# A change to a kernel

A Trainium2 kernel in raw Bass. Each change is traced through the code before it is run; then its result is given, and at the end why.

## The kernel

This version passes the check below. Parts that the changes do not touch are left out, as marked.

~~~python
from contextlib import ExitStack
# ... lines 2 to 7 stand in the diff
AX = mybir.AxisListType
P = 128
UNROLL = 4
WINDOW = 64
# ... lines 12 to 17 stand in the diff
def past(t, n):
    return not isinstance(t, int) or t >= n
def before(t, n):
    return not isinstance(t, int) or t < n
def run_steps(eng, step, total, peel_front, loop_trips):
    first = peel_front * UNROLL
    for t in range(first):
        step(t, t % UNROLL, t // UNROLL)
    with eng.Fori(peel_front, peel_front + loop_trips) as i:
        for s in range(UNROLL):
            step(i * UNROLL + s, s, i)
    for t in range((peel_front + loop_trips) * UNROLL, total):
        step(t, t % UNROLL, t // UNROLL)
def build(nc, x, dst, edges, w1, b1, w2, b2, w3, b3, w_fx, b_fx, w_x, b_x, w_slice, b_slice,
          w_q, w_k, w_v, w_out, b_out, temperature, out):
    N, F = x.shape
    E = edges.shape[0]
    KF = F // P
    H = temperature.shape[1]
    D, G = w_slice.shape
    S = H * G
    PAIRS = S // P
    TILES = -(-N // P)
    NPAD = TILES * P
    LAST_ROWS = N - (TILES - 1) * P
    GROUPS = -(-E // GROUP)
    LAST_EDGES = E - (GROUPS - 1) * GROUP
    LAST_PARTS = LAST_EDGES // ROWS_PER_PART
    CHUNKS = -(-GROUPS // CHUNK_GROUPS)
    CHUNK_EDGES = CHUNK_GROUPS * GROUP
    FULL_CHUNKS = E // CHUNK_EDGES
    TAIL_GROUPS = GROUPS - FULL_CHUNKS * CHUNK_GROUPS
    EDGE_TRIPS = FULL_CHUNKS // UNROLL
# ... lines 51 to 58 left out
    MLP_CHUNKS = (TILES - 1) // 4
    with ExitStack() as ctx:
        def sb(name, shape, dt=F32):
            return ctx.enter_context(nc.sbuf_tensor(name, shape, dt))
        def sem(name):
            return ctx.enter_context(nc.semaphore(name))
        x_sb = sb("x_sb", [P, TILES, F])
        big = sb("big", [P, KF * AGG + KF * NPAD])
        agg = big[:, 0:KF * AGG].rearrange("p (h n) -> p h n", h=KF)
        h1x = big[:, KF * AGG:].rearrange("p (h n) -> p h n", h=KF)
        sw_t = big[:, 0:PAIRS * NPAD].rearrange("p (j n) -> p j n", j=PAIRS)
# ... lines 70 to 83 stand in the diff
        def part(start, size):
            return ring_mem[:, start:start + size]
        h1_t = part(0, 1024).rearrange("p (m n) -> p m n", m=KF)
        h2_t = part(1024, 1024).rearrange("p (m n) -> p m n", m=KF)
# ... lines 88 to 90 left out
        bfx_bc = part(4352, 256).rearrange("p (j c) -> p j c", j=PAIRS)
        wq_sb = part(4608, 64)
        wk_sb = part(4672, 64)
        wv2_sb = part(4736, 128)
# ... lines 95 to 100 stand in the diff
        norm = part(7936, 4)
        rnorm = part(7940, 4)
        att_mx = part(7944, 8)
# ... lines 104 to 107 left out
        k_t = part(5888, 512)
        v_blk = part(6400, 512).rearrange("p (j n) -> p j n", j=PAIRS)
        att = part(6912, 512)
# ... lines 111 to 128 stand in the diff
        rel = sb("rel", [P, CHUNKS * CHUNK_GROUPS, ROWS_PER_PART])
        base_i = xn[:, 2:4, :].rearrange("p b f -> p (b f)").bitcast(I32)
        base_col = sb("base_col", [P, GTILES])
# ... lines 132 to 148 left out
        mx = sb("mx", [P, UNROLL, H])
# ... lines 150 to 156 left out
        g_win = part(3612, 2)
        ps = ctx.enter_context(nc.psum_tensor("ps", [P, 8, 512], F32))
        dst_in = sem("dst_in")
# ... lines 160 to 166 stand in the diff
        dst_clear = sem("dst_clear")
        consts = sem("consts")
        x_clear = sem("x_clear")
        blk_clear = sem("blk_clear")
# ... lines 171 to 176 stand in the diff
        bn_done = sem("bn_done")
        mv1_ready = sem("mv1_ready")
        var1_ready = sem("var1_ready")
        rstd1_ready = sem("rstd1_ready")
        xn1_ready = sem("xn1_ready")
        ln_tp = sem("ln_tp")
        ln_t_ready = sem("ln_t_ready")
# ... lines 184 to 189 stand in the diff
        gen_v = sem("gen_v")
        gen_hot = sem("gen_hot")
# ... lines 192 to 204 left out
        rstd2_ready = sem("rstd2_ready")
# ... lines 206 to 208 left out
        logits_ready = sem("logits_ready")
        biased = sem("biased")
        max_ready = sem("max_ready")
        shifted = sem("shifted")
        exp_ready = sem("exp_ready")
# ... lines 214 to 219 stand in the diff
        sw_sum_clear = sem("sw_sum_clear")
        att_v = sem("att_v")
        att_t = sem("att_t")
# ... lines 223 to 226 left out
        y_psum = sem("y_psum")
# ... lines 228 to 234 stand in the diff
        def _(sp):
            full = FULL_GTILES * P * GROUP
            sp.dma_start(dst_i[:, 0:FULL_GTILES, :],
                         dst[0:full].rearrange("(t p e) -> p t e", p=P, e=GROUP)).then_inc(dst_in, 16)
            sp.wait_ge(dst_clear, 1)
# ... lines 240 to 247 left out
            def chunk(c, s, i):
                if past(c, UNROLL):
                    sp.wait_ge(sums_ready, c - UNROLL + 1)
                if before(c, FULL_CHUNKS):
                    sp.dma_start(ring[:, s].rearrange("p g k f -> p g (k f)"),
                                 edges[bass.ds(c * CHUNK_EDGES, CHUNK_EDGES), :].rearrange(
                                     "(g p k) f -> p g (k f)", p=P, k=ROWS_PER_PART)).then_inc(edge_in[s], 16)
                else:
                    e0 = FULL_CHUNKS * CHUNK_EDGES
                    e1 = (GROUPS - 1) * GROUP
                    sp.dma_start(ring[:, s, 0:TAIL_GROUPS - 1].rearrange("p g k f -> p g (k f)"),
                                 edges[e0:e1, :].rearrange("(g p k) f -> p g (k f)", p=P,
                                                           k=ROWS_PER_PART)).then_inc(edge_in[s], 16)
                    sp.dma_start(ring[0:LAST_PARTS, s, TAIL_GROUPS - 1].rearrange("p k f -> p (k f)"),
                                 edges[e1:E, :].rearrange("(p k) f -> p (k f)",
                                                          k=ROWS_PER_PART)).then_inc(edge_in[s], 16)
                if s == 0 and before(c, FULL_CHUNKS - 1):
                    if past(c, UNROLL):
                        sp.wait_ge(x_in, i * 16)
                    sp.dma_start(tiles_of(i * 2, 2),
                                 x[bass.ds(i * (2 * P), 2 * P), :].rearrange("(t p) f -> p t f", p=P)
                                 ).then_inc(x_in, 16)
            run_steps(sp, chunk, CHUNKS, 1, EDGE_TRIPS - 1)
            sp.wait_ge(x_clear, 1)
            sp.dma_start(x_sb[0:LAST_ROWS, TILES - 1, :], x[(TILES - 1) * P:N, :]).then_inc(x_tail_in, 16)
            sp.wait_ge(edges_done, 1)
            far = sp.value_load(far_i[0:1, 0:1], min_val=0, max_val=1)
            def reload(g, parts):
                sp.wait_ge(gen_group, g + 1)
                rows = bass.ds(g * GROUP, parts * ROWS_PER_PART)
                sp.dma_start(ring[0:parts, 0, 0].rearrange("p k f -> p (k f)"),
                             edges[rows, :].rearrange("(p k) f -> p (k f)", k=ROWS_PER_PART)).then_inc(gen_e_in, 16)
                sp.dma_start(g_dst[0:parts, :],
                             dst[rows].rearrange("(p k) -> p k", k=ROWS_PER_PART)).then_inc(gen_d_in, 16)
            with sp.If(far > 0):
                with sp.Fori(0, GROUPS - 1) as g:
# ... lines 284 to 291 stand in the diff
            bfx = b_fx.rearrange("(j h c) -> h j c", h=2, c=D)
            for hh in range(2):
                sp.dma_start(bfx_bc[hh * G:(hh + 1) * G], bfx[hh:hh + 1].broadcast_to([G, PAIRS, D])
                             ).then_inc(late_in, 16)
                sp.dma_start(wv2_sb[0:D, hh * D:(hh + 1) * D], w_v).then_inc(late_in, 16)
            sp.dma_start(wq_sb[0:D, :], w_q).then_inc(late_in, 16)
            sp.dma_start(wk_sb[0:D, :], w_k).then_inc(late_in, 16)
            def store(t, s, i):
                if s % 2 == 1:
                    sp.wait_ge(y_ready, t + 1)
                    sp.dma_start(out[bass.ds((t - 1) * P, 2 * P), :].rearrange("(t p) f -> p t f", p=P),
                                 o_sb[:, s - 1:s + 1, :]).then_inc(y_out[s // 2], 16)
                elif isinstance(t, int) and t == TILES - 1:
                    sp.wait_ge(y_ready, TILES)
                    sp.dma_start(out[t * P:N, :], o_sb[0:LAST_ROWS, s, :]).then_inc(y_out[0], 16)
            run_steps(sp, store, TILES, 0, MLP_CHUNKS)
            sp.wait_ge(y_out[0], 16 * (MLP_CHUNKS + 1))
            sp.wait_ge(y_out[1], 16 * MLP_CHUNKS)
        @block.gpsimd
        def _(pool):
            pool.memset(dst_i[:, FULL_GTILES, :], 0).then_inc(dst_clear, 1)
            pool.memset(ident[:, :], 0.0).then_inc(consts, 1)
            pool.wait_ge(consts, 1)
            pool.affine_select(out=ident[:, :], in_=ident[:, :], compare_op=ALU.not_equal, fill=1.0, base=0,
# ... lines 316 to 322 stand in the diff
            pool.iota(row_no[:, :], [[0, 1]], base=0, channel_multiplier=1,
                      allow_small_or_imprecise_dtypes=True).then_inc(consts, 1)
            pool.memset(agg[:, 1, :], 0.0).then_inc(agg_clear, 1)
            pool.memset(x_sb[:, TILES - 1, :], 0.0).then_inc(x_clear, 1)
            pool.wait_ge(consts, 7)
            def rstd(mv, dest, n, ready, tiles_ready, step_sem, done, count):
                pool.wait_ge(ready, tiles_ready)
# ... lines 330 to 371 stand in the diff
                pool.tensor_tensor(xo[:, s, :], x_sb[:, bass.ds(t, 1), :].rearrange("p a f -> p (a f)"),
                                   bout_bc, ALU.add).then_inc(xo_ready, 1)
# ... lines 374 to 392 stand in the diff
                               ACT.Copy).then_inc(ln_t_ready, 1)
                act.wait_ge(h1x_psum, i + 1)
                for m in range(KF):
                    act.activation(h1x[:, m, bass.ds(i * 2 * P, n * P)], ps[:, 5, m * 256:m * 256 + n * P],
                                   ACT.Identity, bias=b1_sb[:, m:m + 1]).then_inc(h1x_ready, 1)
# ... lines 398 to 400 left out
            def relus(i, cols):
                act.wait_ge(h1_sum, i + 1)
                act.activation(h1_t[:, :, 0:cols], h1_t[:, :, 0:cols], ACT.Relu).then_inc(h1_ready, 1)
# ... lines 404 to 409 left out
            relus(MLP_CHUNKS, P)
            def copy_xn_t(t, b):
                act.wait_ge(tp_ready, t + 1)
# ... lines 413 to 432 stand in the diff
            act.wait_ge(att_v, 13)
            act.activation(att[0:G, :], att[0:G, :], ACT.Exp).then_inc(att_a, 1)
            def stage_step(t, s, i):
                if past(t, UNROLL):
                    act.wait_ge(y_psum, t - UNROLL + 1)
                act.activation(stage[:, s, :].rearrange("p (j n) -> p j n", j=PAIRS),
                               sw_t[:, :, bass.ds(t * P, P)], ACT.Copy).then_inc(staged, 1)
            act.wait_ge(att_t, 8)
            run_steps(act, stage_step, TILES, 1, MLP_CHUNKS - 1)
        @block.vector
        def _(dve):
            done = [0]
            def then(ins):
                ins.then_inc(prep_v, 1)
                done[0] += 1
                return done[0]
# ... lines 449 to 463 left out
            dve.wait_ge(prep_t, 2)
            then(dve.tensor_copy(base_i[0:1, :], ps[0:1, 5, :]))
            dve.wait_ge(prep_v, then(dve.tensor_reduce(far_col[0:1, 0:1], ps[0:1, 4, 0:P], AX.X, ALU.max)))
            table = then(dve.tensor_scalar(far_i[0:1, 0:1], far_col[0:1, 0:1], float(WINDOW), None, ALU.is_ge))
            dve.wait_ge(prep_v, table)
            dve.wait_ge(agg_clear, 2)
            dve.wait_ge(consts, 7)
# ... lines 471 to 480 stand in the diff
                                 ).then_inc(bn_done, 1)
# ... lines 482 to 485 left out
            def norm_rows(i, n):
                dve.wait_ge(rstd1_ready, i + 1)
                for a in range(n):
                    dve.tensor_scalar(xn[:, a, :], x_sb[:, bass.ds(i * 2 + a, 1), :].rearrange("p a f -> p (a f)"),
                                      mv1[:, a, 0:1], rstd1[:, a:a + 1], ALU.subtract, ALU.mult).then_inc(xn1_ready, 1)
            def chunk(c, s, i):
                if s == 0:
# ... lines 493 to 531 stand in the diff
            dve.wait_ge(groups_added, CREDIT + GROUPS)
            dve.drain().then_inc(edges_done, 1)
            far = dve.value_load(far_i[0:1, 0:1], min_val=0, max_val=1)
            with dve.If(far > 0):
                for n in range(512 // WINDOW):
                    dve.tensor_scalar(g_iota[:, n * WINDOW:(n + 1) * WINDOW], iota_w[:, :], float(n * WINDOW), None,
                                      ALU.add).then_inc(gen_v, 1)
# ... lines 539 to 566 left out
            dve.drain().then_inc(edges_done, 1)
            def add_h1(i, cols):
                dve.wait_ge(l1_psum, i + 1)
                dve.tensor_tensor(h1_t[:, :, 0:cols], ps[:, 0:2, 0:cols], h1x[:, :, bass.ds(i * 4 * P, cols)],
                                  ALU.add).then_inc(h1_sum, 1)
# ... lines 572 to 577 stand in the diff
                                  ALU.add).then_inc(x2_ready, 1)
# ... lines 579 to 585 left out
                for a in range(n):
# ... lines 587 to 620 stand in the diff
                    dve.wait_ge(total_ready, t)
                    dve.reciprocal(rc[:, r, :], sm[:, r, :]).then_inc(recip_ready, 1)
                    dve.wait_ge(recip_ready, t)
                    if isinstance(t, int) and t == TILES:
                        dve.tensor_scalar(rc[:, r, :], rc[:, r, :], row_ok[:, 0:1], None, ALU.mult).then_inc(recip_ready, 1)
# ... lines 626 to 636 stand in the diff
                n_att[0] += 1
                return n_att[0]
            dve.wait_ge(sw_tp, TILES)
            att_step(dve.tensor_copy(s_t, ps[:, 4:6, :]))
            dve.wait_ge(att_t, 1)
# ... lines 642 to 650 left out
            for hh in range(2):
                rows = slice(hh * G, (hh + 1) * G)
# ... lines 653 to 661 left out
            for hh in range(2):
                rows = slice(hh * D, (hh + 1) * D)
# ... lines 664 to 670 left out
            dve.wait_ge(att_t, 6)
# ... lines 672 to 678 left out
            dve.wait_ge(att_t, 7)
            ap = ps[:, 6, 0:PAIRS * G].rearrange("p (j g) -> p j g", j=PAIRS)
            for hh in range(2):
# ... lines 682 to 688 stand in the diff
                if past(t, UNROLL):
                    dve.wait_ge(y_out[s // 2], i * 16)
                dve.tensor_tensor(o_sb[:, s, :], ps[:, s, 0:F], xo[:, s, :], ALU.add).then_inc(y_ready, 1)
            run_steps(dve, finish, TILES, 1, MLP_CHUNKS - 1)
        @block.tensor
        def _(pe):
            mm = nc.tensor.matmul
            tr = nc.tensor.transpose
            pe.wait_ge(consts, 7)
            pe.wait_ge(prep_v, 7)
            for k in range(ROWS_PER_PART):
                for t in range(GTILES):
                    src = rel_g[:, t, :].rearrange("p (e k) -> p k e", k=ROWS_PER_PART)[:, k, :]
                    last = tr(ps[:, 6 + k, t * P:(t + 1) * P], src, ident[:, :])
            last.then_inc(prep_t, 1)
            pe.wait_ge(prep_v, 9)
# ... lines 705 to 726 stand in the diff
                    pe.wait_ge(edge_in[s], i * 16 + 32)
                pe.wait_ge(groups_added, c * CHUNK_GROUPS + (CREDIT - (UNROLL - 1) * CHUNK_GROUPS))
# ... lines 729 to 740 stand in the diff
                        ln_transposes(i, 2)
                    if s == 3:
                        first_layer_x(i, 2)
            def ln_transposes(i, n):
                pe.wait_ge(xn1_ready, i * 2 + n)
                for a in range(n):
                    for k in range(KF):
                        last = tr(ps[:, 4, k * 256 + a * P:k * 256 + (a + 1) * P], xn[:, a, k * P:(k + 1) * P],
                                  ident[:, :])
                last.then_inc(ln_tp, 1)
            def first_layer_x(i, n):
# ... lines 752 to 758 stand in the diff
            ln_transposes(EDGE_TRIPS, 1)
            first_layer_x(EDGE_TRIPS, 1)
            pe.wait_ge(edges_done, 1)
# ... lines 762 to 771 left out
            with pe.If(far > 0):
                with pe.Fori(0, GROUPS - 1) as g:
                    far_group(g, P)
                far_group(GROUPS - 1, LAST_PARTS)
            pe.wait_ge(edges_done, 2)
# ... lines 777 to 783 stand in the diff
                pe.wait_ge(h1_ready, i + 1)
# ... lines 785 to 789 left out
            def layer3(i, n):
# ... lines 791 to 793 left out
                for a in range(n):
                    for k in range(KF):
                        last = mm(ps[:, 4 + a // 2, (a % 2) * F:(a % 2 + 1) * F],
# ... lines 797 to 813 stand in the diff
            def tp_rows(t, s):
                pe.wait_ge(xn2_ready, t + 1)
                for k in range(KF):
# ... lines 817 to 824 stand in the diff
                        pe.wait_ge(biased, t - 1)
                    for k in range(KF):
# ... lines 827 to 845 stand in the diff
            last.then_inc(att_t, 1)
# ... lines 847 to 852 left out
            last.then_inc(att_t, 1)
# ... lines 854 to 905 left out
~~~

## The check

Each version is built for the chip and then run in the instruction-level simulator with its race detector on. The run must end, and the outputs must be finite and agree with the reference within bounds. A version can fail by a data race, a semaphore race, a deadlock, NaN or inf, wrong values, a read of memory that it has not written, or a refusal by the build. The simulator fills memory that was never written with NaN and refuses most reads of bytes that still belong to an earlier tile. The race detector takes semaphore waits and drains, with what follows from them, as order. Queue order serves between TensorE's matmuls and transposes, except in the row-tile case below; on another engine it does not order a compute instruction's write after an earlier compute instruction's read, whatever the distance. It also counts as data races, when nothing orders them, two engines on one PSUM bank and 32-partition quadrant, reads included; two matmuls from different row tiles of one tiling mode into one bank and quadrant; and two Pool instructions in which different Q7 cores both read or both write the same 16 partitions, the cores being counted from each operand's start partition. A wait on an engine's compute instruction covers its earlier compute instructions. Most reads of SBUF or PSUM bytes last written under another tensor's name are refused, padding included.

## Change 1, to the kernel above

~~~diff
--- before.py
+++ after.py
@@ -2,6 +2,7 @@
 import concourse.bass as bass
 from concourse import mybir
 F32 = mybir.dt.float32
+BF16 = mybir.dt.bfloat16
 I32 = mybir.dt.int32
 ALU = mybir.AluOpType
 ACT = mybir.ActivationFunctionType
@@ -12,6 +13,8 @@
 ROWS_PER_PART = 2
 GROUP = P * ROWS_PER_PART
 CHUNK_GROUPS = 4
+SPLIT = 2
+WHOLE = CHUNK_GROUPS - SPLIT
 EPS_LN = 1e-5
 EPS_NORM = 1e-5
 CREDIT = 16
@@ -70,14 +73,6 @@
         tmp = big[:, KF * AGG:]
         dst_f = tmp[:, 0:1024].rearrange("p (t e) -> p t e", t=GTILES)
         rel_g = tmp[:, 1024:2048].rearrange("p (t e) -> p t e", t=GTILES)
-        wx = tmp[:, 2048:3072].rearrange("p (k n) -> p k n", k=KF)
-        wx_t = tmp[:, 3072:4096].rearrange("p (k j n) -> p k j n", k=KF, j=PAIRS)
-        bx_rep = tmp[:, 4096:4608].rearrange("p (j n) -> p j n", j=PAIRS)
-        blk_s = tmp[:, 4608:4736]
-        bx_col = tmp[:, 4736:4740]
-        bsl_bc = tmp[:, 4740:4804]
-        temp_bc = tmp[:, 4804:4812]
-        inv_temp = tmp[:, 4812:4820]
         dst_i = tmp[:, 5000:6024].bitcast(I32).rearrange("p (t e) -> p t e", t=GTILES)
         ring_mem = sb("ring_mem", [P, UNROLL * CHUNK_GROUPS * ROWS_PER_PART * F])
         ring = ring_mem[:, :].rearrange("p (s g k f) -> p s g k f", s=UNROLL, g=CHUNK_GROUPS, k=ROWS_PER_PART)
@@ -95,6 +90,7 @@
         sw_sum = part(4864, 512)
         soft = part(5376, 2048).rearrange("p (b n) -> p b n", b=UNROLL)
         xn_t = part(7424, 512).rearrange("p (b k n) -> p b k n", b=2, k=KF)
+        b3_bc = sw_sum[:, 0:F]
         s_t = part(0, 1024).rearrange("p (k n) -> p k n", k=KF)
         tok = part(1024, 256).rearrange("p (j c) -> p j c", j=PAIRS)
         nb = part(1280, 256).rearrange("p (j c) -> p j c", j=PAIRS)
@@ -111,18 +107,33 @@
         a_blk = part(7424, 512).rearrange("p (j n) -> p j n", j=PAIRS)
         stage = soft
         o_sb = h1_t.rearrange("p m n -> p (m n)").rearrange("p (b f) -> p b f", b=UNROLL)
-        onehot = sb("onehot", [P, 2, CHUNK_GROUPS * ROWS_PER_PART, WINDOW])
-        vw = onehot[:, :, :, :].rearrange("p b g w -> p (b g w)").rearrange("p (j n) -> p j n", j=PAIRS)
+        SPL = SPLIT * ROWS_PER_PART
+        HOT = WHOLE * ROWS_PER_PART
+        hot_f = sb("hot_f", [P, 2, HOT, WINDOW])
+        hot_b = sb("hot_b", [P, 2, SPL, WINDOW], BF16)
+        split_mem = sb("split_mem", [P, 3072])
+        rest = split_mem[:, 0:2048].rearrange("p (b k f) -> p b k f", b=2, k=SPL)
+        low = split_mem[:, 2048:3072].bitcast(BF16).rearrange("p (b k f) -> p b k f", b=2, k=SPL)
+        wc = split_mem[:, 0:1024].rearrange("p (k n) -> p k n", k=KF)
+        c_bc = split_mem[:, 1024:1536]
+        w1b_sb = split_mem[:, 1536:2048].rearrange("p (k n) -> p k n", k=KF)
+        m_blk = split_mem[:, 2048:3072].rearrange("p (j n) -> p j n", j=PAIRS)
+        w2_sb = part(5376, 512).rearrange("p (k n) -> p k n", k=KF)
+        w3_sb = part(5888, 512).rearrange("p (k n) -> p k n", k=KF)
         xn = sb("xn", [P, UNROLL, F])
         xo = xn
+        vw = xn[:, :, :]
         ln_t = sb("ln_t", [P, KF, 2 * P])
-        m_blk = sb("m_blk", [P, PAIRS, F])
-        w1_sb = m_blk[:, :, :]
-        w2_sb = part(5376, 512).rearrange("p (k n) -> p k n", k=KF)
-        w3_sb = part(5888, 512).rearrange("p (k n) -> p k n", k=KF)
-        wc = sb("wc", [P, KF, S])
-        c_bc = sb("c_bc", [P, S])
-        b3_bc = sb("b3_bc", [P, F])
+        w1a_sb = sb("w1a_sb", [P, KF, F])
+        wx = xn[:, :, :].rearrange("p b f -> p (b f)").rearrange("p (k n) -> p k n", k=KF)
+        wx_t = part(6400, 1024).rearrange("p (k j n) -> p k j n", k=KF, j=PAIRS)
+        bx_rep = part(7424, 512).rearrange("p (j n) -> p j n", j=PAIRS)
+        tmp2 = ln_t[:, :, :].rearrange("p k n -> p (k n)")
+        blk_s = tmp2[:, 0:128]
+        bx_col = tmp2[:, 128:132]
+        bsl_bc = tmp2[:, 132:196]
+        temp_bc = tmp2[:, 196:204]
+        inv_temp = tmp2[:, 204:212]
         ident = sb("ident", [P, P])
         ones = sb("ones", [P, 1])
         iota_w = sb("iota_w", [P, WINDOW])
@@ -160,7 +171,7 @@
         edge_in = [sem(f"edge_in{s}") for s in range(UNROLL)]
         x_in = sem("x_in")
         x_tail_in = sem("x_tail_in")
-        prep_in = sem("prep_in")
+        fold_in = sem("fold_in")
         mlp_in = sem("mlp_in")
         w23_in = sem("w23_in")
         late_in = sem("late_in")
@@ -171,6 +182,11 @@
         agg_clear = sem("agg_clear")
         prep_v = sem("prep_v")
         prep_t = sem("prep_t")
+        fold_v = sem("fold_v")
+        fold_t = sem("fold_t")
+        w1b_in = sem("w1b_in")
+        rest_ready = sem("rest_ready")
+        low_ready = sem("low_ready")
         hot_ready = sem("hot_ready")
         sums_ready = sem("sums_ready")
         groups_added = sem("groups_added")
@@ -184,6 +200,7 @@
         h1x_psum = sem("h1x_psum")
         h1x_ready = sem("h1x_ready")
         xb3_ready = sem("xb3_ready")
+        b3_in = sem("b3_in")
         edges_done = sem("edges_done")
         gen_e_in = sem("gen_e_in")
         gen_d_in = sem("gen_d_in")
@@ -214,6 +231,7 @@
         total_ready = sem("total_ready")
         recip_ready = sem("recip_ready")
         sw_ready = sem("sw_ready")
+        xn_used = sem("xn_used")
         sw_tp = sem("sw_tp")
         sw_t_ready = sem("sw_t_ready")
         sw_summed = sem("sw_summed")
@@ -228,7 +246,8 @@
         y_ready = sem("y_ready")
         y_out = [sem(f"y_out{q}") for q in range(2)]
         block = ctx.enter_context(nc.Block())
-        HOT = CHUNK_GROUPS * ROWS_PER_PART
+        def upper(v):
+            return v.bitcast(BF16)[:, 1::2]
         def tiles_of(t0, n):
             return x_sb[:, bass.ds(t0, n), :]
         @block.sync
@@ -284,8 +303,19 @@
                     reload(g, P)
                 reload(GROUPS - 1, LAST_PARTS)
             sp.wait_ge(edges_done, 2)
+            sp.dma_start(w1b_sb, w1[F:2 * F, :].rearrange("(k p) n -> p k n", p=P)).then_inc(w1b_in, 16)
+            sp.dma_start(b3_bc, b3.rearrange("(a n) -> a n", a=1).broadcast_to([P, F])).then_inc(b3_in, 16)
             sp.dma_start(w2_sb, w2.rearrange("(k p) n -> p k n", p=P)).then_inc(w23_in, 16)
             sp.dma_start(w3_sb, w3.rearrange("(k p) n -> p k n", p=P)).then_inc(w23_in, 16)
+            sp.wait_ge(h1x_ready, 2 * (EDGE_TRIPS + 1))
+            sp.dma_start(wx, w_x.rearrange("(k p) n -> p k n", p=P)).then_inc(fold_in, 16)
+            sp.dma_start(bx_col, b_x.rearrange("(j p) -> p j", p=P), allow_slow_non_contiguous=True).then_inc(fold_in, 16)
+            sp.dma_start(bsl_bc, b_slice.rearrange("(a g) -> a g", a=1).broadcast_to([P, G])).then_inc(fold_in, 16)
+            sp.dma_start(temp_bc, temperature.rearrange("a h b c -> a (h b c)").broadcast_to([P, H])
+                         ).then_inc(fold_in, 16)
+            sp.wait_ge(blk_clear, 1)
+            for hh in range(2):
+                sp.dma_start(blk_s[hh * D:(hh + 1) * D, hh * G:(hh + 1) * G], w_slice).then_inc(fold_in, 16)
             sp.dma_start(wfx_sb, w_fx.rearrange("(k p) n -> p k n", p=P)).then_inc(late_in, 16)
             sp.dma_start(wout_sb, w_out.rearrange("(j p) n -> p j n", p=P)).then_inc(late_in, 16)
             sp.dma_start(bout_bc, b_out.rearrange("(a n) -> a n", a=1).broadcast_to([P, F])).then_inc(late_in, 16)
@@ -316,7 +346,6 @@
                                pattern=[[-1, P]], channel_multiplier=1).then_inc(consts, 1)
             pool.iota(iota_w[:, :], [[1, WINDOW]], base=0, channel_multiplier=0,
                       allow_small_or_imprecise_dtypes=True).then_inc(consts, 1)
-            pool.memset(blk_s, 0.0).then_inc(blk_clear, 1)
             pool.memset(half[:, :], -0.5).then_inc(consts, 1)
             pool.memset(eps[:, :], EPS_LN).then_inc(consts, 1)
             pool.memset(ones[:, :], 1.0).then_inc(consts, 1)
@@ -330,42 +359,67 @@
                 pool.tensor_tensor(var_e[:, 0:n], mv, eps[:, 0:n], ALU.add).then_inc(step_sem, 1)
                 pool.wait_ge(step_sem, count)
                 pool.tensor_tensor(dest, var_e[:, 0:n], half[:, 0:n], ALU.pow).then_inc(done, 1)
-            pool.wait_ge(mlp_in, 16 * 4)
             def ln_pair(i, n):
                 rstd(mv1[:, 0:n, 1], rstd1[:, 0:n], n, mv1_ready, i * 2 + n, var1_ready, rstd1_ready, i + 1)
-                pool.wait_ge(xn1_ready, i * 2 + n)
-                pool.tensor_tensor(tiles_of(i * 2, n), tiles_of(i * 2, n),
-                                   b3_bc[:, :].unsqueeze(1).broadcast_to([P, n, F]), ALU.add).then_inc(xb3_ready, 1)
-            with pool.Fori(0, EDGE_TRIPS) as i:
-                ln_pair(i, 2)
+            def low_part(c, b, parts, rows):
+                pool.wait_ge(rest_ready, c + 1)
+                if past(c, 2):
+                    pool.wait_ge(sums_ready, c - 1)
+                v = rest[0:parts, b, 0:rows, :].rearrange("p k f -> p (k f)")
+                pool.tensor_tensor(low[0:parts, b, 0:rows, :].rearrange("p k f -> p (k f)"), v, upper(v),
+                                   ALU.subtract).then_inc(low_ready, 1)
+            def chunk(c, s, i):
+                if before(c, FULL_CHUNKS - 2):
+                    low_part(c + 2, s % 2, P, SPL)
+                elif c == FULL_CHUNKS - 2:
+                    low_part(c + 2, s % 2, LAST_PARTS, (TAIL_GROUPS - WHOLE) * ROWS_PER_PART)
+                if s == 0 and before(c, FULL_CHUNKS - 1):
+                    ln_pair(i, 2)
+            low_part(0, 0, P, SPL)
+            low_part(1, 1, P, SPL)
+            run_steps(pool, chunk, CHUNKS, 0, EDGE_TRIPS - 1)
             ln_pair(EDGE_TRIPS, 1)
+            pool.wait_ge(h1x_ready, 2 * (EDGE_TRIPS + 1))
+            pool.memset(blk_s, 0.0).then_inc(blk_clear, 1)
+            pool.wait_ge(edges_done, 2)
+            pool.wait_ge(b3_in, 16)
+            def add_b3(i, n):
+                pool.tensor_tensor(tiles_of(i * 4, n), tiles_of(i * 4, n),
+                                   b3_bc.unsqueeze(1).broadcast_to([P, n, F]), ALU.add).then_inc(xb3_ready, 1)
             def rstd_chunk(i, n):
                 rstd(mv4[:, 0:n, 1], rstd2[:, bass.ds(i * 4, n)], n, mv2_ready, i * 4 + n, var2_ready,
                      rstd2_ready, i + 1)
+            add_b3(0, 4)
+            add_b3(1, 4)
             rstd_chunk(0, 4)
-            with pool.Fori(1, MLP_CHUNKS) as i:
+            with pool.Fori(1, MLP_CHUNKS - 1) as i:
+                add_b3(i + 1, 4)
                 pool.wait_ge(rstd2_ready, i)
                 rstd_chunk(i, 4)
+            add_b3(MLP_CHUNKS, 1)
+            pool.wait_ge(rstd2_ready, MLP_CHUNKS - 1)
+            rstd_chunk(MLP_CHUNKS - 1, 4)
             pool.wait_ge(rstd2_ready, MLP_CHUNKS)
             rstd_chunk(MLP_CHUNKS, 1)
-            pool.wait_ge(edges_done, 2)
+            pool.wait_ge(xb3_ready, MLP_CHUNKS + 1)
             pool.memset(sw_sum, 0.0).then_inc(sw_summed, 1)
             def soft_step(t, s, i):
+                if past(t, 1) and before(t, TILES + 1):
+                    pool.wait_ge(sw_ready, t)
+                    pool.wait_ge(sw_summed, t)
+                    pool.tensor_tensor(sw_sum, sw_sum, soft[:, (s - 1) % UNROLL, :], ALU.add).then_inc(sw_summed, 1)
                 if before(t, TILES):
                     pool.wait_ge(max_ready, t + 1)
                     v = soft[:, s, :].rearrange("p (h g) -> p h g", h=H)
                     pool.tensor_tensor(v, v, mx[:, s, :].unsqueeze(2).broadcast_to([P, H, G]),
                                        ALU.subtract).then_inc(shifted, 1)
-                if past(t, 1):
-                    pool.wait_ge(sw_ready, t)
-                    pool.wait_ge(sw_summed, t)
-                    pool.tensor_tensor(sw_sum, sw_sum, soft[:, (s - 1) % UNROLL, :], ALU.add).then_inc(sw_summed, 1)
             run_steps(pool, soft_step, TILES + 1, 1, (TILES - 1) // UNROLL - 1)
             pool.wait_ge(sw_tp, TILES)
             pool.wait_ge(sw_summed, TILES + 1)
             pool.memset(v_blk, 0.0).then_inc(att_clear, 1)
             pool.memset(a_blk, 0.0).then_inc(att_clear, 1)
             pool.wait_ge(late_in, 16 * 9)
+            pool.wait_ge(att_t, 8)
             def residual(t, s, i):
                 if past(t, UNROLL):
                     pool.wait_ge(y_ready, t - UNROLL + 1)
@@ -374,19 +428,10 @@
             run_steps(pool, residual, TILES, 1, MLP_CHUNKS - 1)
         @block.scalar
         def _(act):
-            act.dma_start(wx, w_x.rearrange("(k p) n -> p k n", p=P)).then_inc(prep_in, 16)
-            act.dma_start(bx_col, b_x.rearrange("(j p) -> p j", p=P), allow_slow_non_contiguous=True).then_inc(prep_in, 16)
-            act.dma_start(bsl_bc, b_slice.rearrange("(a g) -> a g", a=1).broadcast_to([P, G])).then_inc(prep_in, 16)
-            act.dma_start(temp_bc, temperature.rearrange("a h b c -> a (h b c)").broadcast_to([P, H])
-                          ).then_inc(prep_in, 16)
-            act.dma_start(w1_sb, w1.rearrange("(k p) n -> p k n", p=P)).then_inc(mlp_in, 16)
+            act.dma_start(w1a_sb[:, :, :], w1[0:F, :].rearrange("(k p) n -> p k n", p=P)).then_inc(mlp_in, 16)
             act.dma_start(b1_sb[:, :], b1.rearrange("(m p) -> p m", p=P), allow_slow_non_contiguous=True).then_inc(mlp_in, 16)
             act.dma_start(b2_sb[:, :], b2.rearrange("(m p) -> p m", p=P), allow_slow_non_contiguous=True).then_inc(mlp_in, 16)
-            act.dma_start(b3_bc[:, :], b3.rearrange("(a n) -> a n", a=1).broadcast_to([P, F])).then_inc(mlp_in, 16)
-            act.wait_ge(blk_clear, 1)
-            for hh in range(2):
-                act.dma_start(blk_s[hh * D:(hh + 1) * D, hh * G:(hh + 1) * G], w_slice).then_inc(prep_in, 16)
-            act.wait_ge(mlp_in, 16 * 4)
+            act.wait_ge(mlp_in, 16 * 3)
             def ln_pair(i, n):
                 act.wait_ge(ln_tp, i + 1)
                 act.activation(ln_t[:, :, 0:n * P], ps[:, 4, :].rearrange("p (k c) -> p k c", k=KF)[:, :, 0:n * P],
@@ -413,20 +458,20 @@
                 act.activation(xn_t[:, b], ps[:, 2 + b, 0:2 * P].rearrange("p (k n) -> p k n", k=KF),
                                ACT.Copy).then_inc(xn_t_ready, 1)
             def soft_step(t, s, i):
+                if past(t, 3):
+                    act.wait_ge(sw_tp, t - 2)
+                    act.activation(sw_t[:, :, bass.ds((t - 3) * P, P)],
+                                   ps[:, 6 + (s - 3) % 2, :].rearrange("p (j n) -> p j n", j=PAIRS),
+                                   ACT.Copy).then_inc(sw_t_ready, 1)
                 if before(t, TILES - 1):
                     if past(t, 1):
                         act.wait_ge(logits_ready, t)
                     copy_xn_t(t + 1, (s + 1) % 2)
-                if past(t, 2):
-                    act.wait_ge(sw_tp, t - 1)
-                    act.activation(sw_t[:, :, bass.ds((t - 2) * P, P)],
-                                   ps[:, 6 + s % 2, :].rearrange("p (j n) -> p j n", j=PAIRS),
-                                   ACT.Copy).then_inc(sw_t_ready, 1)
                 if before(t, TILES):
                     act.wait_ge(shifted, t + 1)
                     act.activation(soft[:, s, :], soft[:, s, :], ACT.Exp).then_inc(exp_ready, 1)
             copy_xn_t(0, 0)
-            run_steps(act, soft_step, TILES + 2, 1, (TILES - 1) // UNROLL - 1)
+            run_steps(act, soft_step, TILES + 3, 2, (TILES - 1) // UNROLL - 2)
             act.wait_ge(att_clear, 1)
             act.wait_ge(att_t, 4)
             act.activation(q_t[0:D, :], ps[0:D, 0, :], ACT.Copy, scale=SCALE).then_inc(att_a, 1)
@@ -471,10 +516,22 @@
             dve.tensor_scalar(row_ok[:, :], row_no[:, :], float(LAST_ROWS), None, ALU.is_lt).then_inc(groups_added, CREDIT)
             base_regs = [dve.alloc_register(f"base{n}") for n in range(UNROLL * CHUNK_GROUPS)]
             base_of = [None] * len(base_regs)
-            def build_hot(c, b):
-                dve.tensor_tensor(onehot[:, b], iota_w[:, :].unsqueeze(1).broadcast_to([P, HOT, WINDOW]),
-                                  rel[:, bass.ds(c * CHUNK_GROUPS, CHUNK_GROUPS), :].rearrange("p g k -> p (g k)")
-                                  .unsqueeze(2).broadcast_to([P, HOT, WINDOW]), ALU.is_equal).then_inc(hot_ready, 1)
+            def one_hot(dest, c, first, n, done):
+                where = rel[:, bass.ds(c * CHUNK_GROUPS + first, n), :].rearrange("p g k -> p (g k)")
+                shape = [P, n * ROWS_PER_PART, WINDOW]
+                dve.tensor_tensor(dest, iota_w[:, :].unsqueeze(1).broadcast_to(shape),
+                                  where.unsqueeze(2).broadcast_to(shape), ALU.is_equal).then_inc(done, 1)
+            def hot_whole(c, b):
+                one_hot(hot_f[:, b], c, 0, WHOLE, hot_ready)
+            def hot_parts(c, b):
+                one_hot(hot_b[:, b], c, WHOLE, SPLIT, hot_ready)
+            def c_buf(s):
+                return s % 2
+            def split_rest(c, s, i, parts, rows, loads):
+                dve.wait_ge(edge_in[s], i * 16 + loads * 16)
+                v = ring[0:parts, s, WHOLE:, :, :].rearrange("p g k f -> p (g k f)")[:, 0:rows * F]
+                dve.tensor_tensor(rest[0:parts, c_buf(s), 0:rows, :].rearrange("p k f -> p (k f)"), v, upper(v),
+                                  ALU.subtract).then_inc(rest_ready, 1)
             def norm_stats(i, n):
                 for a in range(n):
                     dve.bn_stats(bn6[:, a, :], x_sb[:, bass.ds(i * 2 + a, 1), :].rearrange("p a f -> p (a f)")
@@ -493,39 +550,35 @@
                     dve.load(base_regs, base_i[0:1, bass.ds(i * (UNROLL * CHUNK_GROUPS), UNROLL * CHUNK_GROUPS)])
                     for n, r in enumerate(base_regs):
                         base_of[n] = dve.snap(r, min_val=0, max_val=N)
-                if before(c, CHUNKS - 1):
-                    build_hot(c + 1, (s + 1) % 2)
                 dve.wait_ge(sums_ready, c + 1)
+                ahead = []
+                if before(c, FULL_CHUNKS - 2):
+                    trip = i if s < 2 else i + 1
+                    ahead.append(lambda: split_rest(c + 2, (s + 2) % UNROLL, trip, P, SPL, 1))
+                elif c == FULL_CHUNKS - 2:
+                    ahead.append(lambda: split_rest(c + 2, (s + 2) % UNROLL, (c + 2) // UNROLL, LAST_PARTS,
+                                                    (TAIL_GROUPS - WHOLE) * ROWS_PER_PART, 2))
+                if before(c, CHUNKS - 2):
+                    ahead.append(lambda: hot_whole(c + 2, s % 2))
+                    ahead.append(lambda: hot_parts(c + 2, s % 2))
                 for g in range(CHUNK_GROUPS if before(c, FULL_CHUNKS) else TAIL_GROUPS):
                     dve.wait_ge(groups_added, c * CHUNK_GROUPS + (CREDIT + g))
                     win = agg[:, :, bass.ds(base_of[s * CHUNK_GROUPS + g], WINDOW)]
                     dve.tensor_tensor(win, win, ps[:, s, g * P:(g + 1) * P].rearrange("p (h n) -> p h n", h=KF),
                                       ALU.add).then_inc(groups_added, 1)
+                    if ahead:
+                        ahead.pop(0)()
                 if before(c, FULL_CHUNKS - 1):
                     if s == 0:
                         dve.wait_ge(x_in, i * 16 + 16)
                         norm_stats(i, 2)
                     if s == 1:
                         norm_rows(i, 2)
-            build_hot(0, 0)
-            dve.wait_ge(prep_in, 16 * 6)
-            dve.wait_ge(prep_v, then(dve.tensor_scalar(inv_temp, temp_bc, 0.1, 5.0, ALU.max, ALU.min)))
-            then(dve.reciprocal(inv_temp, inv_temp))
-            fold = then(dve.tensor_copy(bx_rep, bx_col.unsqueeze(2).broadcast_to([P, PAIRS, P])))
-            dve.wait_ge(prep_t, 3)
-            for k in range(KF):
-                n = then(dve.tensor_copy(wx_t[:, k].rearrange("p j n -> p (j n)"), ps[:, 6 + k, :]))
-            dve.wait_ge(prep_t, 4)
-            dve.wait_ge(prep_v, n)
-            inv_all = inv_temp.unsqueeze(2).broadcast_to([P, H, G])
-            def heads(v):
-                return v.rearrange("p (h g) -> p h g", h=H)
-            for k in range(KF):
-                then(dve.tensor_tensor(heads(wc[:, k, :]), heads(ps[:, 6 + k, :]), inv_all, ALU.mult))
-            dve.wait_ge(prep_v, then(dve.tensor_tensor(heads(c_bc[:, :]), heads(ps[:, 5, :]),
-                                                       bsl_bc.unsqueeze(1).broadcast_to([P, H, G]), ALU.add)))
-            dve.wait_ge(prep_v, then(dve.tensor_tensor(heads(c_bc[:, :]), heads(c_bc[:, :]), inv_all, ALU.mult)))
-            run_steps(dve, chunk, CHUNKS, 0, EDGE_TRIPS)
+            for c in range(2):
+                hot_whole(c, c)
+                split_rest(c, c, 0, P, SPL, 1)
+                hot_parts(c, c)
+            run_steps(dve, chunk, CHUNKS, 0, EDGE_TRIPS - 1)
             dve.wait_ge(x_tail_in, 16)
             norm_stats(EDGE_TRIPS, 1)
             norm_rows(EDGE_TRIPS, 1)
@@ -572,6 +625,7 @@
             def residual(i, n):
                 if past(i, 1):
                     dve.wait_ge(var2_ready, i)
+                dve.wait_ge(xb3_ready, i + 1)
                 dve.wait_ge(l3_psum, i + 1)
                 rows = tiles_of(i * 4, n)
                 dve.tensor_tensor(rows, rows, ps[:, 4:6, :].rearrange("p b (t f) -> p (b t) f", f=F)[:, 0:n, :],
@@ -587,34 +641,49 @@
                     dve.bn_aggr(mv4[:, a, :], bn6[:, a, :]).then_inc(mv2_ready, 1)
                 dve.wait_ge(mv2_ready, i * 4 + n)
                 dve.tensor_copy(mean2[:, bass.ds(i * 4, n)], mv4[:, 0:n, 0]).then_inc(mean2_ready, 1)
+            def heads(v):
+                return v.rearrange("p (h g) -> p h g", h=H)
+            folded = [0]
+            def fold_step(ins):
+                ins.then_inc(fold_v, 1)
+                folded[0] += 1
+                return folded[0]
             dve.wait_ge(h1x_ready, 2 * (EDGE_TRIPS + 1))
-            dve.wait_ge(xb3_ready, EDGE_TRIPS + 1)
             add_h1(0, 4 * P)
+            dve.wait_ge(fold_in, 16 * 6)
+            dve.wait_ge(fold_v, fold_step(dve.tensor_scalar(inv_temp, temp_bc, 0.1, 5.0, ALU.max, ALU.min)))
+            fold_step(dve.reciprocal(inv_temp, inv_temp))
+            fold_step(dve.tensor_copy(bx_rep, bx_col.unsqueeze(2).broadcast_to([P, PAIRS, P])))
             add_h1(1, 4 * P)
             residual(0, 4)
+            dve.wait_ge(fold_t, 1)
+            for k in range(KF):
+                fold_step(dve.tensor_copy(wx_t[:, k].rearrange("p j n -> p (j n)"), ps[:, 6 + k, :]))
             with dve.Fori(1, MLP_CHUNKS - 1) as i:
                 add_h1(i + 1, 4 * P)
                 residual(i, 4)
+            inv_all = inv_temp.unsqueeze(2).broadcast_to([P, H, G])
+            dve.wait_ge(fold_t, 2)
+            for k in range(KF):
+                fold_step(dve.tensor_tensor(heads(wc[:, k, :]), heads(ps[:, 6 + k, :]), inv_all, ALU.mult))
             add_h1(MLP_CHUNKS, P)
             residual(MLP_CHUNKS - 1, 4)
+            dve.wait_ge(fold_t, 3)
+            dve.wait_ge(fold_v, fold_step(dve.tensor_tensor(heads(c_bc), heads(ps[:, 6, :]),
+                                                            bsl_bc.unsqueeze(1).broadcast_to([P, H, G]), ALU.add)))
+            dve.wait_ge(fold_v, fold_step(dve.tensor_tensor(heads(c_bc), heads(c_bc), inv_all, ALU.mult)))
             residual(MLP_CHUNKS, 1)
             dve.wait_ge(rstd2_ready, MLP_CHUNKS + 1)
             def normalise(t, s):
                 if past(t, UNROLL):
-                    dve.wait_ge(sw_tp, t - UNROLL + 1)
+                    dve.wait_ge(xn_used, t - UNROLL + 1)
                 dve.tensor_scalar(xn[:, s, :], x_sb[:, bass.ds(t, 1), :].rearrange("p a f -> p (a f)"),
                                   mean2[:, bass.ds(t, 1)], rstd2[:, bass.ds(t, 1)], ALU.subtract, ALU.mult
                                   ).then_inc(xn2_ready, 1)
             def soft_step(t, s, i):
-                if before(t, TILES):
-                    dve.wait_ge(logits_ready, t + 1)
-                    if past(t, UNROLL):
-                        dve.wait_ge(sw_tp, t - UNROLL + 1)
-                        dve.wait_ge(sw_summed, t - UNROLL + 2)
-                    dve.tensor_tensor(soft[:, s, :], ps[:, s % 2, :], c_bc[:, :], ALU.add).then_inc(biased, 1)
-                    dve.wait_ge(biased, t + 1)
-                    dve.tensor_reduce(mx[:, s, :], heads(soft[:, s, :]), AX.X, ALU.max).then_inc(max_ready, 1)
-                if past(t, 1) and before(t, TILES + 1):
+                if before(t, TILES - 1):
+                    normalise(t + 1, (s + 1) % UNROLL)
+                if past(t, 1):
                     r = (s - 1) % UNROLL
                     dve.wait_ge(exp_ready, t)
                     dve.tensor_reduce(sm[:, r, :], heads(soft[:, r, :]), AX.X, ALU.add).then_inc(total_ready, 1)
@@ -626,11 +695,17 @@
                         dve.wait_ge(recip_ready, t + 1)
                     dve.tensor_tensor(heads(soft[:, r, :]), heads(soft[:, r, :]),
                                       rc[:, r, :].unsqueeze(2).broadcast_to([P, H, G]), ALU.mult).then_inc(sw_ready, 1)
-                if before(t, TILES - 2):
-                    normalise(t + 2, (s + 2) % UNROLL)
+                if before(t, TILES):
+                    dve.wait_ge(logits_ready, t + 1)
+                    if past(t, UNROLL):
+                        dve.wait_ge(sw_tp, t - UNROLL + 1)
+                        dve.wait_ge(sw_summed, t - UNROLL + 2)
+                    dve.tensor_tensor(soft[:, s, :], ps[:, s % 2, :], c_bc, ALU.add).then_inc(biased, 1)
+                    dve.wait_ge(biased, t + 1)
+                    dve.tensor_reduce(mx[:, s, :], heads(soft[:, s, :]), AX.X, ALU.max).then_inc(max_ready, 1)
+            dve.wait_ge(fold_t, 3)
             normalise(0, 0)
-            normalise(1, 1)
-            run_steps(dve, soft_step, TILES + 1, 1, (TILES - 1) // UNROLL - 2)
+            run_steps(dve, soft_step, TILES + 1, 1, (TILES - 1) // UNROLL - 1)
             n_att = [0]
             def att_step(ins):
                 ins.then_inc(att_v, 1)
@@ -682,7 +757,7 @@
                 rows = slice(hh * G, (hh + 1) * G)
                 att_step(dve.tensor_copy(a_blk[rows, :, hh * G:(hh + 1) * G], ap[rows]))
             dve.wait_ge(att_t, 8)
-            att_step(dve.tensor_copy(m_blk[:, :, :], ps[:, 4:6, :].rearrange("p b (j f) -> p (b j) f", f=F)))
+            att_step(dve.tensor_copy(m_blk, ps[:, 4:6, :].rearrange("p b (j f) -> p (b j) f", f=F)))
             def finish(t, s, i):
                 dve.wait_ge(y_psum, t + 1)
                 dve.wait_ge(xo_ready, t + 1)
@@ -705,22 +780,10 @@
             for t in range(GTILES):
                 tr(ps[0:1, 5, t * P:(t + 1) * P], base_col[:, t:t + 1], ident[:, :])
             tr(ps[0:1, 4, 0:P], far_one[:, 0:1], ident[:, :]).then_inc(prep_t, 1)
-            pe.wait_ge(prep_in, 16 * 6)
-            pe.wait_ge(prep_v, 23)
-            for k in range(KF):
-                for j in range(PAIRS):
-                    last = tr(ps[:, 6 + k, j * P:(j + 1) * P], wx[:, k, j * P:(j + 1) * P], ident[:, :])
-            last.then_inc(prep_t, 1)
-            pe.wait_ge(prep_v, 25)
-            for j in range(PAIRS):
-                for k in range(KF):
-                    mm(ps[:, 6 + k, j * P:(j + 1) * P], lhsT=wx_t[:, k, j, :], rhs=blk_s, start=True, stop=True)
-                last = mm(ps[:, 5, j * P:(j + 1) * P], lhsT=bx_rep[:, j, :], rhs=blk_s, start=True, stop=True)
-            last.then_inc(prep_t, 1)
-            pe.wait_ge(prep_v, 29)
-            pe.wait_ge(mlp_in, 16 * 4)
+            pe.wait_ge(prep_v, 19)
+            pe.wait_ge(mlp_in, 16 * 3)
             def chunk(c, s, i):
-                pe.wait_ge(hot_ready, c + 1)
+                pe.wait_ge(hot_ready, c * 2 + 2)
                 if before(c, FULL_CHUNKS):
                     pe.wait_ge(edge_in[s], i * 16 + 16)
                 else:
@@ -729,12 +792,24 @@
                 groups = CHUNK_GROUPS if before(c, FULL_CHUNKS) else TAIL_GROUPS
                 for g in range(groups):
                     parts = P if before(c, FULL_CHUNKS) or g < groups - 1 else LAST_PARTS
+                    if g == WHOLE:
+                        pe.wait_ge(low_ready, c + 1)
                     for h in range(KF):
-                        for k in range(ROWS_PER_PART):
-                            last = mm(ps[:, s, g * P + h * WINDOW:g * P + (h + 1) * WINDOW],
-                                      lhsT=ring[0:parts, s, g, k, h * P:(h + 1) * P],
-                                      rhs=onehot[0:parts, s % 2, g * ROWS_PER_PART + k, :],
-                                      start=(k == 0), stop=(k == ROWS_PER_PART - 1))
+                        cols = slice(h * P, (h + 1) * P)
+                        terms = []
+                        if g < WHOLE:
+                            for k in range(ROWS_PER_PART):
+                                terms.append((ring[0:parts, s, g, k, cols],
+                                              hot_f[0:parts, s % 2, g * ROWS_PER_PART + k, :]))
+                        else:
+                            for k in range(ROWS_PER_PART):
+                                n = (g - WHOLE) * ROWS_PER_PART + k
+                                for v in (upper(ring[0:parts, s, g, k, cols]), upper(rest[0:parts, s % 2, n, cols]),
+                                          low[0:parts, s % 2, n, cols]):
+                                    terms.append((v, hot_b[0:parts, s % 2, n, :]))
+                        for n, (v, hot) in enumerate(terms):
+                            last = mm(ps[:, s, g * P + h * WINDOW:g * P + (h + 1) * WINDOW], lhsT=v, rhs=hot,
+                                      start=(n == 0), stop=(n == len(terms) - 1))
                 last.then_inc(sums_ready, 1)
                 if before(c, FULL_CHUNKS - 1):
                     if s == 2:
@@ -752,7 +827,7 @@
                 pe.wait_ge(ln_t_ready, i + 1)
                 for m in range(KF):
                     for k in range(KF):
-                        last = mm(ps[:, 5, m * 256:m * 256 + n * P], lhsT=w1_sb[:, k, m * P:(m + 1) * P],
+                        last = mm(ps[:, 5, m * 256:m * 256 + n * P], lhsT=w1a_sb[:, k, m * P:(m + 1) * P],
                                   rhs=ln_t[:, k, 0:n * P], start=(k == 0), stop=(k == KF - 1))
                 last.then_inc(h1x_psum, 1)
             run_steps(pe, chunk, CHUNKS, 0, EDGE_TRIPS)
@@ -777,7 +852,7 @@
             def layer1(i, cols):
                 for m in range(KF):
                     for k in range(KF):
-                        last = mm(ps[:, m, 0:cols], lhsT=w1_sb[:, KF + k, m * P:(m + 1) * P],
+                        last = mm(ps[:, m, 0:cols], lhsT=w1b_sb[:, k, m * P:(m + 1) * P],
                                   rhs=agg[:, k, bass.ds(i * 4 * P, cols)], start=(k == 0), stop=(k == KF - 1))
                 last.then_inc(l1_psum, 1)
             def layer2(i, cols):
@@ -797,17 +872,32 @@
                                   lhsT=h2_t[:, k, a * P:(a + 1) * P], rhs=w3_sb[:, k, :],
                                   start=(k == 0), stop=(k == KF - 1))
                 last.then_inc(l3_psum, 1)
+            pe.wait_ge(w1b_in, 16)
             layer1(0, 4 * P)
             pe.wait_ge(w23_in, 32)
             layer2(0, 4 * P)
             layer1(1, 4 * P)
             layer3(0, 4)
+            pe.wait_ge(fold_in, 16 * 6)
+            for k in range(KF):
+                for j in range(PAIRS):
+                    last = tr(ps[:, 6 + k, j * P:(j + 1) * P], wx[:, k, j * P:(j + 1) * P], ident[:, :])
+            last.then_inc(fold_t, 1)
             with pe.Fori(1, MLP_CHUNKS - 1) as i:
                 layer2(i, 4 * P)
                 layer1(i + 1, 4 * P)
                 layer3(i, 4)
+            pe.wait_ge(fold_v, 5)
+            for j in range(PAIRS):
+                for k in range(KF):
+                    last = mm(ps[:, 6 + k, j * P:(j + 1) * P], lhsT=wx_t[:, k, j, :], rhs=blk_s, start=True, stop=True)
+            last.then_inc(fold_t, 1)
             layer2(MLP_CHUNKS - 1, 4 * P)
             layer1(MLP_CHUNKS, P)
+            pe.wait_ge(fold_v, 7)
+            for j in range(PAIRS):
+                last = mm(ps[:, 6, j * P:(j + 1) * P], lhsT=bx_rep[:, j, :], rhs=blk_s, start=True, stop=True)
+            last.then_inc(fold_t, 1)
             layer3(MLP_CHUNKS - 1, 4)
             layer2(MLP_CHUNKS, P)
             layer3(MLP_CHUNKS, 1)
@@ -817,8 +907,13 @@
                     last = tr(ps[:, 2 + s % 2, k * P:(k + 1) * P], xn[:, s, k * P:(k + 1) * P], ident[:, :])
                 last.then_inc(tp_ready, 1)
             def soft_step(t, s, i):
-                if before(t, TILES - 1):
-                    tp_rows(t + 1, (s + 1) % UNROLL)
+                r = (s - 3) % UNROLL
+                if past(t, 3):
+                    pe.wait_ge(sw_ready, t - 2)
+                    for k in range(KF):
+                        last = mm(ps[:, 4 + k, :], lhsT=xn[:, r, k * P:(k + 1) * P], rhs=soft[:, r, :],
+                                  start=isinstance(t, int) and t == 3, stop=isinstance(t, int) and t == TILES + 2)
+                    last.then_inc(xn_used, 1)
                 if before(t, TILES):
                     pe.wait_ge(xn_t_ready, t + 1)
                     if past(t, 2):
@@ -827,19 +922,17 @@
                         last = mm(ps[:, s % 2, :], lhsT=xn_t[:, s % 2, k, :], rhs=wc[:, k, :],
                                   start=(k == 0), stop=(k == KF - 1))
                     last.then_inc(logits_ready, 1)
-                if past(t, 2):
-                    r = (s - 2) % UNROLL
-                    pe.wait_ge(sw_ready, t - 1)
-                    for k in range(KF):
-                        mm(ps[:, 4 + k, :], lhsT=xn[:, r, k * P:(k + 1) * P], rhs=soft[:, r, :],
-                           start=isinstance(t, int) and t == 2, stop=isinstance(t, int) and t == TILES + 1)
-                    if past(t, 4):
-                        pe.wait_ge(sw_t_ready, t - 3)
+                if past(t, 3):
+                    if past(t, 5):
+                        pe.wait_ge(sw_t_ready, t - 4)
                     for j in range(PAIRS):
-                        last = tr(ps[:, 6 + s % 2, j * P:(j + 1) * P], soft[:, r, j * P:(j + 1) * P], ident[:, :])
+                        last = tr(ps[:, 6 + (s - 3) % 2, j * P:(j + 1) * P], soft[:, r, j * P:(j + 1) * P], ident[:, :])
                     last.then_inc(sw_tp, 1)
+                if before(t, TILES - 1):
+                    tp_rows(t + 1, (s + 1) % UNROLL)
+            pe.wait_ge(fold_v, 9)
             tp_rows(0, 0)
-            run_steps(pe, soft_step, TILES + 2, 1, (TILES - 1) // UNROLL - 1)
+            run_steps(pe, soft_step, TILES + 3, 2, (TILES - 1) // UNROLL - 2)
             pe.wait_ge(sw_summed, TILES + 1)
             for j in range(PAIRS):
                 last = mm(ps[:, 0, j:j + 1], lhsT=sw_sum[:, j * P:(j + 1) * P], rhs=ones[:, 0:1], start=True, stop=True)
~~~

### Trace

1. The diff in order.
 - BF16 and SPLIT=WHOLE=2 are added. The fold scratch leaves `tmp`.
 - `onehot` becomes `hot_f` and `hot_b`. `split_mem` holds `rest`/`low`, later `wc`, `c_bc`, `w1b_sb`, `m_blk`. `b3_bc` aliases `sw_sum`, `vw` and `wx` alias `xn`, and blk_s, bx_col and others alias `ln_t`. `wx_t` and `bx_rep` go into `ring_mem`.
 - Semaphores added: fold_in, fold_v, fold_t, w1b_in, b3_in, rest_ready, low_ready, xn_used.
 - SP gets the late weight and fold loads. Pool gets `low_part` and `add_b3`, and a reordered softmax. ACT runs its sw_t copies three steps late.
 - DVE builds hot and rest two chunks ahead, folds inside the MLP, and reorders the softmax.
 - PE uses three bf16 terms for groups 2 and 3, late folds, and a lag of 3 in the softmax.

2. Shapes. `rest` is 2·4·256 = 2048 floats. `low` is 1024 floats, which is 2048 bf16 = 2·4·256. Later wc takes 0:1024, c_bc 1024:1536, w1b 1536:2048 and m_blk 2048:3072, all disjoint. Ring parts: w2 5376:5888, w3 5888:6400, wx_t 6400:7424, bx_rep 7424:7936, also disjoint. Removed tensors total 3840 floats (onehot 1024, m_blk 1024, wc 1024, c_bc 512, b3 256). New ones total 512+128+3072+512 = 4224, so growth is 1.5 KiB. The full total cannot be formed.

3. Is the split exact? `upper(v)` takes odd bf16 elements, the truncated high half of little-endian fp32. Subtraction leaves at most 16 significant bits, the second split at most 8, so `low` fits bf16. Starts are 2-byte aligned, which the Trainium skill (SBUF, operand start alignment) accepts for a 2-byte dtype. The hot operand is bf16 0/1. Each group closes before the next `start`, so clearing the bank's bits loses no partial sum.

4. Chunk counters. Initially DVE does chunks 0 and 1: hot_ready 4, rest_ready 2. PE chunk 0 waits hot_ready 2, chunk 1 waits 4. At c=0, DVE waits sums_ready 1, then builds chunk 2 in buffer 0: its readers were PE chunk 0 (sums_ready) and Pool's `low_part(0)`, which PE awaited by `low_ready, c + 1`. At c=2 (s=2), chunk 4 uses slot 0 with trip i+1, giving edge_in[0] ≥ 32, the second load. `low_part(4)` waits sums_ready 3, so chunk 2's low reads are over. A slot reload waits for sums_ready of its old chunk, which follows low_ready, rest_ready and DVE's ring read. Closed.

5. Last chunks. With FULL = 4·EDGE_TRIPS or more, c = FULL-2 is peeled since only EDGE_TRIPS-1 trips loop, so `c == FULL_CHUNKS - 2` sees an int. The tail waits two loads. Three `ahead` items are popped by a chunk of four groups. Does the tail cover every partition PE reads? It writes 0:LAST_PARTS for (TAIL_GROUPS-2)·2 rows. With TAIL_GROUPS 3, the third group is the last and uses exactly those. With 4 and LAST_PARTS below P, group 2 would read stale rest rows. The sizes deciding this are not printed; it stays a residual risk.

6. PE start wait. Old constants: 29 counts nine fold steps, so the prep steps before are 20. Step 18 reads bank 5, step 19 bank 4, step 20 only SBUF. `wait_ge(prep_v, 19)` therefore covers every PSUM read.

7. Pool `ln_pair` lost its xn1_ready wait. Can rstd1 be overwritten during norm_rows(i)? ln_pair(i+1) waits mv1_ready of trip i+1, issued by DVE after norm_rows(i); that wait covers the earlier instruction. Deadlock check: Pool step 4i supplies low 4i+2 before waiting on stats, and DVE reaches stats of chunk 4i with already supplied lows. No cycle.

8. `xn` and `ln_t` reuse. SP and Pool wait `h1x_ready, 2 * (EDGE_TRIPS + 1)`, following PE's last reads of both and, through xn1_ready, DVE's last load of base_i. blk_s is cleared, then loaded after blk_clear. fold_in receives 1+1+1+1+2 = 6 loads, matching 96.

9. b3. `add_b3` waits edges_done 2 and b3_in 16. Calls cover 0, 1, 2..M-1, M; residual(i) waits xb3_ready i+1. The sw_sum clear waits M+1, so the aliased b3 is dead.

10. Fold. fold_v: 1,2,3 setup; 4,5 wx_t; 6,7 wc; 8,9 c_bc. PE transposes after fold_in, waits 5 before writing banks 6/7 again, and 7 before bank 6 for the bias. DVE waits fold_t 1, 2, 3 respectively. PE reaches fold_t 2 after layer3(M-2), which DVE's loop consumed; fold_t 3 precedes layer3(M-1), needing only fold_v 7, which DVE gives before add_h1(M). No cycle. inv_temp's reciprocal (2) is covered at wc through PE's wait for 5. soft slots 2 and 3 and xn_t are rewritten only after logits or transposes that follow these PE reads.

11. Softmax, t=8. DVE normalises tile 9 into slot 1 after xn_used 6, which is tile 5's accumulation in PE step 8. That needs sw_ready 6, from DVE step 6. PE logits 8 need xn_t_ready 9, from ACT step 7. DVE then waits exp_ready 8 (ACT step 7) and logits_ready 9. Overwriting soft slot 0 waits sw_tp 5 and sw_summed 6, both for tile 4. Pool sums tile 7 before shifting tile 8; DVE likewise gives sw_ready first. No backward wait.

12. PSUM and ends. Tile 5's transpose uses bank 6+(5%2)=7 and waits sw_t_ready 4, tile 3's copy from bank 7. tp_rows(9) writes bank 3 after xn_t_ready 9, which follows the copy of tile 7. The accumulation starts at t=3 and stops at TILES+2, tile TILES-1. ACT and PE loops cover 8..TILES-2, DVE 4..TILES-2, with the rest peeled, so `before(t, TILES - 1)` holds in the loops.

13. Attention reuse. vw in xn starts after sw_tp TILES; xo is written after att_t 8, when vw's matmuls are over. m_blk bytes were last read as `low` before edges_done. The attention lines left out may constrain this further; they do not decide on what is printed.

14. Weighing. No certain fault appears. The riskiest new access is DVE's overwrite of `rest`, closed by `dve.wait_ge(sums_ready, c + 1)` together with PE's `low_ready` wait. The open items are the unprinted tail size, total space, and hidden uses of HOT or mlp_in. The forecast is a pass.

Verdict before the run: it passes the check (chance of passing: 77 in 100).

### Result

The version passed the check.

## Why change 1 passed

A near version failed with a data race:

~~~text
RaceCondition: Single-core race (core 0)
WRITE(xn) without proper synchronization with prior op READ(xn) which is PE instruction #3330, but this WRITE is only synchronized with PE instructions through #3329. The current op is SDMA packets on HWDGE queue of SP (qSPDynamicHW) engines 0,1,2,3,4,5,6,7,8,9,10,11,12,13,14,15 (#132 on engine 0).
Prior Instruction I-2424 :  PE Matmult wait:S[xn1_ready]>=49 out=[dt.float32@ps_set+2048:[[4096, 128], [1, 128]]] in=[dt.float32@ident_set:[[128, 128], [1, 128]], dt.float32@xn_set:[[1024, 128], [1, 128]]] start_tensor_calc=True stop_tensor_calc=True is_transpose=True tile_size=(128, 128) tile_position=(0, 0) 
[cut]
~~~

From that version to this one:

~~~diff
--- before.py
+++ after.py
@@ -308,4 +308,5 @@
             sp.dma_start(w2_sb, w2.rearrange("(k p) n -> p k n", p=P)).then_inc(w23_in, 16)
             sp.dma_start(w3_sb, w3.rearrange("(k p) n -> p k n", p=P)).then_inc(w23_in, 16)
+            sp.wait_ge(h1x_ready, 2 * (EDGE_TRIPS + 1))
             sp.dma_start(wx, w_x.rearrange("(k p) n -> p k n", p=P)).then_inc(fold_in, 16)
             sp.dma_start(bx_col, b_x.rearrange("(j p) -> p j", p=P), allow_slow_non_contiguous=True).then_inc(fold_in, 16)
~~~

The change moves `wx` into `xn`, bytes that PE reads in `ln_transposes(EDGE_TRIPS, 1)`. In both versions SP first executes `sp.wait_ge(edges_done, 2)`. That semaphore comes from DVE after the edge sums, and DVE has waited for nothing PE does after its last chunk, so it leaves those final transposes open.

The near version lacked only `sp.wait_ge(h1x_ready, 2 * (EDGE_TRIPS + 1))`. The message names the pair: SP's DMA writing `xn` against PE #3330, a transpose from `xn` that waits for `xn1_ready` 49, with PE ordered only through #3329. As 49 is `i * 2 + n` with i = `EDGE_TRIPS` and n = 1, `EDGE_TRIPS` is 24.

The added wait asks for 50. ACT posts two `h1x_ready` per trip over 25 trips, each after `h1x_psum`. PE posts that after `ln_t_ready`, and ACT posts `ln_t_ready` after `ln_tp`, which the last transpose carries. So the final transposes are complete before `wx` lands. The same wait protects `ln_t`, which now holds `bx_col`, `bsl_bc` and `temp_bc`.

The deciding rule is the message's: the write needs a wait that reaches the read. The DMA page of the Trainium skill adds that any semaphore wait happens on the issuing sequencer before dispatch. The near version on a chip: not run.

The trace in hindsight. Step 8 decided it, closing the `xn` and `ln_t` reuse with the very wait that the near version lacks. Step 14 ranked another access, `rest`, as riskiest.

Step 2 is false at "New ones total 512+128+3072+512 = 4224, so growth is 1.5 KiB": `hot_b` is 2·4·64 = 512 bf16, or 256 floats, so the new total is 4352 and the growth over 3840 is 512 floats, 2 KiB.

Step 5's `FULL = 4·EDGE_TRIPS` or more follows from the printed `EDGE_TRIPS = FULL_CHUNKS // UNROLL`. Steps 5, 13 and 14 left the tail size, the attention lines, total space and hidden uses of `HOT` and `mlp_in` open; the pass settles these for the simulator and the build at this shape.

To carry over. When a DMA destination is moved onto a buffer that another engine still reads, follow the issuing queue's wait back to that engine's last read, including the peeled tail call; a phase semaphore from a third engine may stop short of it.
